# A change to a kernel

A Trainium2 kernel in Tile for eight cores. Each change is traced through the code before it is run; then its result is given, and at the end why.

## The reference

~~~python
import numpy as np
import jax
import jax.numpy as jnp
def _softmax(x, axis=-1):
    return jax.nn.softmax(x, axis=axis)
def _gelu(x):
    return jax.nn.gelu(x, approximate=True)
def _silu(x):
    return jax.nn.silu(x)
def _sigmoid(x):
    return jax.nn.sigmoid(x)
def _layernorm(x, axis=-1, eps=1e-05):
    m = jnp.mean(x, axis=axis, keepdims=True)
    v = jnp.var(x, axis=axis, keepdims=True)
    return (x - m) / jnp.sqrt(v + eps)
def _scatter_add(tgt, idx, src, axis=0):
    return tgt.at[idx].add(src)
def _segment_sum(src, seg, n):
    return jax.ops.segment_sum(src, seg, n)
kernel_name = 'mk_recurrent_d1_jaxref_r4_aa4fe6'
def setup_float32(seed: int=0):
    np.random.seed(seed)
    _w = jnp.asarray
    def _L0_attn_setup():
        import jax, jax.numpy as jnp
        import numpy as np
        D_MODEL = 512
        N_HEADS = 16
        SEQ_LEN = 512
        BATCH = 2
        BIAS_MAX = 8.0
        def alibi_bias(n_heads, seq_len, dtype):
            pos = jnp.arange(1 - seq_len, 1, dtype=dtype)
            m = jnp.arange(1, n_heads + 1, dtype=dtype) * (BIAS_MAX / n_heads)
            slopes = 1.0 / 2.0 ** m
            return pos[None, :] * slopes[:, None]
        key = jax.random.key(0)
        k1, k2, k3 = jax.random.split(key, 3)
        s = 1.0 / np.sqrt(D_MODEL)
        x = jax.random.normal(k1, (BATCH, SEQ_LEN, D_MODEL), dtype=jnp.float32)
        Wqkv = jax.random.normal(k2, (3 * D_MODEL, D_MODEL), dtype=jnp.float32) * s
        b_qkv = jnp.zeros((3 * D_MODEL,), dtype=jnp.float32)
        Wout = jax.random.normal(k3, (D_MODEL, D_MODEL), dtype=jnp.float32) * s
        b_out = jnp.zeros((D_MODEL,), dtype=jnp.float32)
        return {'x': x, 'Wqkv': Wqkv, 'b_qkv': b_qkv, 'Wout': Wout, 'b_out': b_out}
    _L0_attn_in = _L0_attn_setup()
    def _L0_ffn_setup():
        import jax, jax.numpy as jnp
        import numpy as np
        DIM = 512
        HIDDEN = 2048
        NUM_EXPERTS = 2
        BATCH, SEQ = (4, 256)
        key = jax.random.key(0)
        k1, k2, k3, k4 = jax.random.split(key, 4)
        x = jax.random.normal(k1, (BATCH, SEQ, DIM), dtype=jnp.float32)
        w_router = jax.random.normal(k2, (NUM_EXPERTS, DIM), dtype=jnp.float32) * (1.0 / np.sqrt(DIM))
        w_fc = jax.random.normal(k3, (NUM_EXPERTS, HIDDEN, DIM), dtype=jnp.float32) * (1.0 / np.sqrt(DIM))
        w_proj = jax.random.normal(k4, (NUM_EXPERTS, DIM, HIDDEN), dtype=jnp.float32) * (1.0 / np.sqrt(HIDDEN))
        return {'x': x, 'w_router': w_router, 'w_fc': w_fc, 'w_proj': w_proj}
    _L0_ffn_in = _L0_ffn_setup()
    _d = {'L0_attn_x': _L0_attn_in['x'], 'L0_attn_Wqkv': _L0_attn_in['Wqkv'], 'L0_attn_b_qkv': _L0_attn_in['b_qkv'], 'L0_attn_Wout': _L0_attn_in['Wout'], 'L0_attn_b_out': _L0_attn_in['b_out'], 'L0_ffn_w_router': _L0_ffn_in['w_router'], 'L0_ffn_w_fc': _L0_ffn_in['w_fc'], 'L0_ffn_w_proj': _L0_ffn_in['w_proj']}
    _x0 = _d['L0_attn_x']
    _d['L0_attn_x'] = jax.random.normal(jax.random.fold_in(jax.random.key(0), 1), (8, 512, 512), dtype=_x0.dtype)
    del _x0
    return _d
def reference_float32(L0_attn_x, L0_attn_Wqkv, L0_attn_b_qkv, L0_attn_Wout, L0_attn_b_out, L0_ffn_w_router, L0_ffn_w_fc, L0_ffn_w_proj):
    def _L0_attn_ref(x, Wqkv, b_qkv, Wout, b_out):
        import jax, jax.numpy as jnp
        import numpy as np
        D_MODEL = 512
        N_HEADS = 16
        SEQ_LEN = 512
        BATCH = 2
        BIAS_MAX = 8.0
        def alibi_bias(n_heads, seq_len, dtype):
            pos = jnp.arange(1 - seq_len, 1, dtype=dtype)
            m = jnp.arange(1, n_heads + 1, dtype=dtype) * (BIAS_MAX / n_heads)
            slopes = 1.0 / 2.0 ** m
            return pos[None, :] * slopes[:, None]
        B, S, D = x.shape
        H = N_HEADS
        hd = D // H
        scale = 1.0 / jnp.sqrt(jnp.asarray(hd, dtype=x.dtype))
        qkv = x @ Wqkv.T + b_qkv
        q, k, v = jnp.split(qkv, 3, axis=-1)
        q = q.reshape(B, S, H, hd)
        k = k.reshape(B, S, H, hd)
        v = v.reshape(B, S, H, hd)
        scores = jnp.einsum('bqhd,bkhd->bhqk', q, k) * scale
        bias = alibi_bias(H, S, x.dtype)
        scores = scores + bias[None, :, None, :]
        causal = jnp.tril(jnp.ones((S, S), dtype=bool))
        scores = jnp.where(causal[None, None, :, :], scores, jnp.asarray(-1000000000.0, dtype=x.dtype))
        p = jax.nn.softmax(scores, axis=-1)
        ctx = jnp.einsum('bhqk,bkhd->bqhd', p, v).reshape(B, S, D)
        return ctx @ Wout.T + b_out
    def _L0_ffn_ref(x, w_router, w_fc, w_proj):
        import jax, jax.numpy as jnp
        import numpy as np
        DIM = 512
        HIDDEN = 2048
        NUM_EXPERTS = 2
        BATCH, SEQ = (4, 256)
        bsz, seq, dim = x.shape
        num_experts = w_router.shape[0]
        x_flat = x.reshape(-1, dim)
        logits = x_flat @ w_router.T
        probs = jax.nn.softmax(logits, axis=-1)
        top_idx = jnp.argmax(probs, axis=-1)
        top_weight = jnp.take_along_axis(probs, top_idx[:, None], axis=1)[:, 0]
        h = jnp.einsum('nd,ehd->enh', x_flat, w_fc)
        a = jnp.square(jnp.where(h >= 0, h, 0.5 * h))
        expert_out = jnp.einsum('enh,edh->end', a, w_proj)
        mask = (top_idx[None, :] == jnp.arange(num_experts)[:, None]).astype(x.dtype)
        out = jnp.einsum('end,en->nd', expert_out, mask * top_weight[None, :])
        return out.reshape(bsz, seq, dim)
    x = L0_attn_x
    xn = _layernorm(x, axis=-1)
    s = _L0_attn_ref(xn, L0_attn_Wqkv, L0_attn_b_qkv, L0_attn_Wout, L0_attn_b_out)
    g = _silu(_L0_ffn_ref(xn, L0_ffn_w_router, L0_ffn_w_fc, L0_ffn_w_proj))
    x = x + s * g
    return x
_drawn_inputs = setup_float32
def setup_float32(seed=0):
    import zlib
    import numpy as np
    out = dict(_drawn_inputs(seed))
    spreads = {'L0_attn_b_qkv': (0.0, 0.1), 'L0_attn_b_out': (0.0, 0.1)}
    factors = {}
    for name, (base, spread) in spreads.items():
        noise = np.random.default_rng([zlib.crc32(name.encode()), seed]).standard_normal(out[name].shape)
        drawn = base * np.exp(spread * noise) if base else spread * noise
        out[name] = jnp.asarray(drawn.astype(out[name].dtype))
    for name, factor in factors.items():
        out[name] = (out[name] * factor).astype(out[name].dtype)
    return out
def setup_inputs():
    return {k: jnp.asarray(v).astype(jnp.bfloat16) for k, v in setup_float32(0).items()}
def reference(**inputs):
    out = reference_float32(**{k: v.astype(jnp.float32) for k, v in inputs.items()})
    return jax.tree.map(lambda v: v.astype(jnp.bfloat16), out)
~~~

## The kernel

This version passes the check below.

~~~python
import numpy as np
import concourse.bass as bass
from concourse import mybir
from concourse.kernels.custom_comms.operand import get_peer_info
from concourse.libnrt import PhysicalAddress
from concourse.replica_groups import logical_to_physical_core_id
BF = mybir.dt.bfloat16
F32 = mybir.dt.float32
F16 = mybir.dt.float16
I32 = mybir.dt.int32
ACT = mybir.ActivationFunctionType
ALU = mybir.AluOpType
AX = mybir.AxisListType
ET = mybir.EngineType
H = 16
NS = 576
def input_shard_spec():
    return {"L0_attn_x": (("core_a", "core_b", "hbm"), None, None)}
def _qwidth(h):
    return 128 if h < 2 else 256 if h < 4 else 512
def _exp_pieces():
    cols, table = {}, []
    for h in range(H):
        slope = 2.0 ** (-(h + 1) * 0.5)
        R = _qwidth(h)
        for kt in range(4):
            for a in range(0, 512, R):
                if a + R <= 128 * kt:
                    continue
                cols[h, kt, a] = len(table)
                k = 128 * kt + np.arange(128)
                table.append(slope * (k - (a + R / 2)))
    return cols, np.stack(table, 1).astype(np.float32)
EXP = {0: 0, 1: 0, 3: 1, 4: 1}
SLOT = {0: 0, 1: 128, 3: 320, 4: 448}
TBLK = {0: [0, 4], 1: [0, 1, 3, 4], 2: [0, 1, 2, 3, 4], 3: [0, 1, 2, 3, 4]}
def kernel(tc, ins, outs):
    nc = tc.nc
    x, wqkv, bqkv = ins["L0_attn_x"], ins["L0_attn_Wqkv"], ins["L0_attn_b_qkv"]
    wout, bout = ins["L0_attn_Wout"], ins["L0_attn_b_out"]
    wr, wfc, wproj = ins["L0_ffn_w_router"], ins["L0_ffn_w_fc"], ins["L0_ffn_w_proj"]
    out = outs[0]
    V, S, G, PE = nc.vector, nc.scalar, nc.gpsimd, nc.tensor
    ecols, etab = _exp_pieces()
    NE = etab.shape[1]
    p = np.arange(128)
    tok = p[:, None] + 128 * np.arange(4)[None, :]
    blk = np.stack([p, 128 + p, 256 + p % 64, 320 + p, 448 + p], 1)
    thr = np.tile(64.0 * np.arange(9)[None, :], (128, 1))
    slopes = np.tile((2.0 ** (-0.5 * np.arange(1, 17)))[None, :], (128, 1))
    f32c = np.concatenate([etab, 575.0 - tok, blk, thr, slopes, tok], 1).astype(np.float32)
    f16c = np.concatenate([np.eye(128), (p[:, None] < p[None, :])], 1).astype(np.float16)
    f32d = nc.inline_tensor(f32c, name="f32c")
    f16d = nc.inline_tensor(f16c, name="f16c")
    from contextlib import ExitStack
    with ExitStack() as st:
        cst = st.enter_context(tc.sbuf_pool(name="cst", bufs=1))
        wrk = st.enter_context(tc.sbuf_pool(name="wrk", bufs=2))
        psum = st.enter_context(tc.psum_pool(name="psum", bufs=1))
        def ps(tag, bufs, dtype=F32, shape=(128, 512)):
            return psum.tile(list(shape), dtype, name=tag, tag=tag, bufs=bufs)
        x_sb = cst.tile([128, 4, 512], BF, name="x_sb")
        for t in range(4):
            (nc.sync if t % 2 == 0 else S).dma_start(out=x_sb[:, t, :], in_=x[0, t * 128 : (t + 1) * 128, :])
        fc = cst.tile([128, f32c.shape[1]], F32, name="fc")
        hc = cst.tile([128, f16c.shape[1]], F16, name="hc")
        bqk = cst.tile([8, 128], BF, name="bqk")
        wr2 = cst.tile([2, 512], BF, name="wr2")
        brow = cst.tile([1, 1024], BF, name="brow")
        idb = cst.tile([128, 128], BF, name="idb")
        pm = cst.tile([2, 128], BF, name="pm")
        ones16 = cst.tile([128, 128], F16, name="ones16")
        onesb = cst.tile([128, 128], BF, name="onesb")
        zrow = cst.tile([64, 512], BF, name="zrow")
        sched = tc.manual_schedule(engines={ET.PE, ET.Pool, ET.SP})
        sched.__enter__()
        G.dma_start(out=wr2[:], in_=wr[:, :])
        G.dma_start(out=bqk[:], in_=bqkv[0:1024].rearrange("(t p) -> t p", p=128))
        G.memset(pm[:], 1.0)
        G.affine_select(out=pm[:], in_=pm[:], pattern=[[0, 128]], compare_op=ALU.is_ge, fill=-1.0, base=0, channel_multiplier=-1)
        G.memset(idb[:], 1.0)
        G.affine_select(out=idb[:], in_=idb[:], pattern=[[1, 128]], compare_op=ALU.is_equal, fill=0.0, base=0, channel_multiplier=-1)
        G.dma_start(out=brow[:, 0:512], in_=bqkv[1024:1536].unsqueeze(0))
        G.dma_start(out=hc[:], in_=f16d[:, :])
        G.dma_start(out=fc[:], in_=f32d[:, :])
        G.dma_start(out=brow[:, 512:1024], in_=bout[:].unsqueeze(0))
        G.memset(onesb[:], 1.0)
        G.memset(ones16[:], 1.0)
        G.memset(zrow[:], 0.0)
        ebias = fc[:, 0:NE]
        c575 = fc[:, NE : NE + 4]
        cblk = fc[:, NE + 4 : NE + 9]
        cthr = fc[:, NE + 9 : NE + 18]
        cslope = fc[:, NE + 18 : NE + 34]
        cqpos = fc[:, NE + 34 : NE + 38]
        id16 = hc[:, 0:128]
        tri16 = hc[:, 128:256]
        epst = cst.tile([128, 1], F32, name="epst")
        V.memset(epst[:], 1e-5)
        warm = cst.tile([128, 512], BF, name="warm")
        V.memset(warm[:], 0.0)
        wact = cst.tile([128, 1], F32, name="wact")
        S.activation(out=wact[:], in_=epst[:], func=ACT.Sqrt)
        woT = cst.tile([128, 4, 512], BF, name="woT")
        wfT = cst.tile([128, 2 * 4 * 2048], BF, name="wfT")
        wpT = cst.tile([128, 2 * 16 * 512], BF, name="wpT")
        xs = cst.tile([128, 4, NS], BF, name="xs")
        qT_all = cst.tile([128, 2048], BF, name="qT")
        kT_all = cst.tile([128, 2048], BF, name="kT")
        qT = [qT_all[:, g * 512 : g * 512 + 512] for g in range(4)]
        kT = [kT_all[:, g * 512 : g * 512 + 512] for g in range(4)]
        v_sb = cst.tile([128, 4, 512], BF, name="v_sb")
        s_sb = cst.tile([128, 4, 512], BF, name="s_sb")
        ctxT_all = cst.tile([128, 2048], BF, name="ctxT")
        ctxT = [ctxT_all[:, g * 512 : g * 512 + 512] for g in range(4)]
        ppT = [cst.tile([128, 512], BF, name=f"ppT{b}") for b in range(5)]
        hw = cst.tile([128, 4], F32, name="hw")
        early = late = cst
        dpool = st.enter_context(tc.tile_pool(name="dram", bufs=1, space=bass.MemoryType.DRAM))
        xs_d = dpool.tile([NS, 512], BF, name="xs_d")
        r0 = cst.tile([128, 4096], BF, name="r0", tag="r0")
        r1 = cst.tile([128, 4096], BF, name="r1", tag="r1")
        wqT = [v.rearrange("p (k n) -> p k n", k=4) for v in (r0[:, 0:2048], r0[:, 2048:4096], r1[:, 0:2048])]
        xnTa = r1[:, 2048:4096].rearrange("p (k n) -> p k n", k=4)
        for i, a, b in ((0, 128, 256), (1, 128, 256), (2, 0, 512), (0, 256, 512), (1, 256, 512), (0, 0, 128), (1, 0, 128)):
            nc.sync.dma_start_transpose(out=wqT[i][:, :, a:b], in_=wqkv[i * 512 + a : i * 512 + b, :])
        wf4 = wfT[:].rearrange("p (e k n) -> p e k n", e=2, k=4)
        wp4 = wpT[:].rearrange("p (e j n) -> p e j n", e=2, j=16)
        def load_fc(e):
            for q in range(4):
                r = slice(q * 512, q * 512 + 512)
                nc.sync.dma_start_transpose(out=wf4[:, e, :, r], in_=wfc[e, r, :])
        def load_proj(e, qs=(0, 1, 2, 3)):
            for q in qs:
                r = slice(q * 512, q * 512 + 512)
                nc.sync.dma_start_transpose(out=wp4[:, e, q * 4 : q * 4 + 4, :], in_=wproj[e, :, r])
        load_fc(0)
        xn = early.tile([128, 4, 512], BF, name="xn")
        mv = early.tile([128, 4, 2], F32, name="mv")
        rstd = early.tile([128, 4], F32, name="rstd")
        for i in range(9):
            w = ps("av", 2)
            PE.matmul(w[:], lhsT=warm[:, 0:128], rhs=warm[:], start=True, stop=True)
        wdp = ps("s", 4)
        PE.matmul(wdp[:], lhsT=pm[:], rhs=wr2[:], start=True, stop=True)
        wd = wdp[:]
        bvb = cst.tile([128, 512], BF, name="bvb")
        bob = cst.tile([128, 512], BF, name="bob")
        bqkT = cst.tile([128, 8], F32, name="bqkT")
        def bn(t):
            st6 = wrk.tile([128, 6], F32, name="st6")
            V.bn_stats(out=st6[:], in_=x_sb[:, t, :])
            V.bn_aggr(out=mv[:, t, :], in_=st6[:])
            S.activation(out=rstd[:, t : t + 1], in_=mv[:, t, 1:2], func=ACT.Sqrt, bias=epst[:])
        tps = {}
        def norm(t):
            V.reciprocal(out=rstd[:, t : t + 1], in_=rstd[:, t : t + 1])
            V.tensor_scalar(
                out=xn[:, t, :], in0=x_sb[:, t, :], scalar1=mv[:, t, 0:1], scalar2=rstd[:, t : t + 1],
                op0=ALU.subtract, op1=ALU.mult,
            )
            tps[t] = tp = ps("hp", 2, BF)
            for k in range(4):
                PE.transpose(tp[:, k * 128 : (k + 1) * 128], xn[:, t, k * 128 : (k + 1) * 128], idb[:])
            for i in range(2):
                w = ps("av", 2)
                PE.matmul(w[:], lhsT=warm[:, 0:128], rhs=warm[:], start=True, stop=True)
        def tcopy(t):
            S.copy(out=xnTa[:, :, t * 128 : (t + 1) * 128], in_=tps[t][:].rearrange("p (k q) -> p k q", k=4))
        dl = early.tile([128, 4], F32, name="dl")
        e0 = early.tile([128, 4], F16, name="e0")
        ne0 = early.tile([128, 4], F32, name="ne0")
        sc = early.tile([128, 5], F32, name="sc")
        sci = early.tile([128, 5], I32, name="sci")
        eoi = cst.tile([128, 10], I32, name="eoi")
        sc16 = early.tile([128, 4], F16, name="sc16")
        dn = early.tile([128, 1], F32, name="dn")
        with tc.manual_schedule(engines={ET.DVE, ET.Activation}):
            bn(0)
            bn(1)
            norm(0)
            bn(2)
            tcopy(0)
            norm(1)
            bn(3)
            tcopy(1)
            norm(2)
            tcopy(2)
            norm(3)
            tcopy(3)
            for t in range(4):
                junk = wrk.tile([128, 512], F32, name="th")
                V.scalar_tensor_tensor(
                    out=junk[:], in0=x_sb[:, t, :], scalar=mv[:, t, 0:1], in1=wd[:], op0=ALU.subtract, op1=ALU.mult,
                    accum_out=dl[:, t : t + 1],
                )
            S.activation(out=wact[:], in_=rstd[:, 3:4], func=ACT.Exp)
            V.tensor_tensor(out=dl[:], in0=dl[:], in1=rstd[:], op=ALU.mult)
            V.tensor_scalar(out=e0[:], in0=dl[:], scalar1=0.0, scalar2=None, op0=ALU.is_ge)
            V.tensor_scalar(out=ne0[:], in0=dl[:], scalar1=0.0, scalar2=None, op0=ALU.is_lt)
            V.tensor_tensor(out=sc[:, 0:4], in0=ne0[:], in1=c575, op=ALU.mult)
        bps = ps("av", 2, BF)
        PE.transpose(bps[:, 0:8], bqk[:], idb[0:8, 0:8])
        V.tensor_copy(out=bqkT[:], in_=bps[:, 0:8])
        bb = ps("av", 2)
        PE.matmul(bb[:], lhsT=onesb[0:1, :], rhs=brow[:, 0:512], start=True, stop=True)
        S.copy(out=bvb[:], in_=bb[:])
        def val(t):
            a = ps("av", 2)
            for k in range(4):
                PE.matmul(a[:], lhsT=xnTa[:, k, t * 128 : (t + 1) * 128], rhs=wqT[2][:, k, :], start=k == 0, stop=k == 3)
            V.tensor_tensor(out=v_sb[:, t, :], in0=a[:], in1=bvb[:], op=ALU.add)
        def qk(g, parts=(0, 1)):
            for which in parts:
                dst = (qT, kT)[which]
                a = ps("hp", 2)
                o = g * 128
                for k in range(4):
                    PE.matmul(a[:], lhsT=wqT[which][:, k, o : o + 128], rhs=xnTa[:, k, :], start=k == 0, stop=k == 3)
                bc = bqkT[:, which * 4 + g : which * 4 + g + 1]
                V.tensor_scalar(out=dst[g], in0=a[:], scalar1=bc, scalar2=None, op0=ALU.add)
        def reload_fc():
            for q in range(4):
                r = slice(q * 512, q * 512 + 512)
                nc.sync.dma_start_transpose(out=wf4[:, 0, :, r], in_=wfc[bass.ds(emid, 1), r, :].rearrange("e n k -> (e n) k"))
        def reload_proj():
            for q in range(4):
                r = slice(q * 512, q * 512 + 512)
                nc.sync.dma_start_transpose(out=wp4[:, 0, q * 4 : q * 4 + 4, :], in_=wproj[bass.ds(emid, 1), :, r].rearrange("e n k -> (e n) k"))
        scale = 32.0 ** -0.5
        fsum = cst.tile([128, 9], F32, name="fsum")
        pts = {}
        later = []
        def do_later(n):
            for f, c in later[:n]:
                f(c)
            del later[:n]
        pending = []
        def flush():
            while pending:
                pt = pending.pop()
                G.affine_select(
                    out=pt[:, :, 0:128], in_=pt[:, :, 0:128], pattern=[[0, 4], [1, 128]], compare_op=ALU.is_ge, fill=0.0,
                    base=0, channel_multiplier=-1,
                )
        def scores(g, kt):
            flush()
            q0 = 128 * kt
            pt = late.tile([128, 4, 512 - q0], BF, name=f"pt{kt}", bufs=2)
            sps = [ps("s", 4) for i in range(4)]
            for i in range(4):
                r = slice(32 * i, 32 * i + 32)
                PE.matmul(sps[i][:, q0:512], lhsT=kT[g][r, q0 : q0 + 128], rhs=qT[g][r, q0:512], start=True, stop=True)
            for i in range(4):
                h = 4 * g + i
                R = _qwidth(h)
                for a in range(0, 512, R):
                    lo, hi = max(a, q0), a + R
                    if hi <= lo:
                        continue
                    c = ecols[h, kt, a]
                    S.activation(
                        out=pt[:, i, lo - q0 : hi - q0], in_=sps[i][:, lo:hi], func=ACT.Exp, bias=ebias[:, c : c + 1], scale=scale
                    )
            pending.append(pt)
            pts[g, kt] = pt
        def av(g):
            flush()
            cp = ps("av", 2)
            dp = ps("av", 2)
            for kt in range(4):
                for i in range(4):
                    r = slice(32 * i, 32 * i + 32)
                    PE.matmul(dp[r, 128 * kt : 512], lhsT=onesb[:, 0:32], rhs=pts[g, kt][:, i, :], start=kt == 0, stop=kt == 3, tile_position=(0, 32 * i))
            for kt in range(4):
                for i in range(4):
                    h = 4 * g + i
                    r = slice(32 * i, 32 * i + 32)
                    PE.matmul(cp[r, 128 * kt : 512], lhsT=v_sb[:, kt, h * 32 : h * 32 + 32], rhs=pts[g, kt][:, i, :], start=kt == 0, stop=kt == 3, tile_position=(0, 32 * i))
            dsb = wrk.tile([128, 512], F32, name="dsb")
            csb = wrk.tile([128, 512], F32, name="csb")
            S.activation(out=dsb[:], in_=dp[:], func=ACT.Copy, accum_out=fsum[:, g : g + 1])
            S.copy(out=csb[:], in_=cp[:])
            def piece(c):
                r = slice(c * 128, c * 128 + 128)
                V.reciprocal(out=dsb[:, r], in_=dsb[:, r])
                G.tensor_tensor(out=ctxT[g][:, r], in0=csb[:, r], in1=dsb[:, r], op=ALU.mult)
            def total(c):
                junk = wrk.tile([128, 512], F32, name="csb")
                S.activation(out=junk[:], in_=dsb[:], func=ACT.Copy, accum_out=fsum[:, 4 + g : 5 + g])
            later.extend((piece, c) for c in range(4))
            later.append((total, 0))
        def exact_attention():
            iok = wrk.tile([128, 512], F32, name="th")
            G.iota(iok[:], pattern=[[1, 512]], base=0, channel_multiplier=0, allow_small_or_imprecise_dtypes=True)
            with tc.For_i(0, 4, 1) as g:
                kst = wrk.tile([128, 512], BF, name="lr", tag="lr")
                V.tensor_copy(out=kst[:], in_=kT_all[:, bass.ds(g * 512, 512)])
                vst = wrk.tile([128, 4, 128], BF, name="lm", tag="lm")
                V.tensor_copy(out=vst[:], in_=v_sb[:, :, bass.ds(g * 128, 128)])
                slp = wrk.tile([128, 4], F32, name="slp")
                V.tensor_copy(out=slp[:], in_=cslope[:, bass.ds(g * 4, 4)])
                with tc.For_i(0, 4, 1) as qt:
                    qst = wrk.tile([128, 128], BF, name="qst")
                    V.tensor_copy(out=qst[:], in_=qT_all[:, bass.ds(g * 512 + qt * 128, 128)])
                    qp = wrk.tile([128, 1], F32, name="qp")
                    V.tensor_copy(out=qp[:], in_=cqpos[:, bass.ds(qt, 1)])
                    cp = ps("av", 2)
                    for i in range(4):
                        r = slice(32 * i, 32 * i + 32)
                        sp = ps("s", 4)
                        PE.matmul(sp[:], lhsT=qst[r, :], rhs=kst[r, :], start=True, stop=True)
                        bt = wrk.tile([128, 512], F32, name="dsb")
                        V.tensor_scalar(out=bt[:], in0=iok[:], scalar1=qp[:], scalar2=-1e30, op0=ALU.is_gt, op1=ALU.mult)
                        V.scalar_tensor_tensor(out=bt[:], in0=iok[:], scalar=slp[:, i : i + 1], in1=bt[:], op0=ALU.mult, op1=ALU.add)
                        V.scalar_tensor_tensor(out=bt[:], in0=sp[:], scalar=scale, in1=bt[:], op0=ALU.mult, op1=ALU.add)
                        nm = wrk.tile([128, 1], F32, name="nm")
                        V.tensor_reduce(out=nm[:], in_=bt[:], axis=AX.X, op=ALU.max)
                        V.tensor_scalar(out=nm[:], in0=nm[:], scalar1=-1.0, scalar2=None, op0=ALU.mult)
                        den = wrk.tile([128, 1], F32, name="den")
                        S.activation(out=bt[:], in_=bt[:], func=ACT.Exp, bias=nm[:], accum_out=den[:])
                        V.reciprocal(out=den[:], in_=den[:])
                        pn = wrk.tile([128, 512], BF, name="u")
                        V.tensor_scalar(out=pn[:], in0=bt[:], scalar1=den[:], scalar2=None, op0=ALU.mult)
                        tp = ps("hp", 2, BF)
                        for kt in range(4):
                            PE.transpose(tp[:, kt * 128 : kt * 128 + 128], pn[:, kt * 128 : kt * 128 + 128], idb[:])
                        pT = wrk.tile([128, 512], BF, name="pT")
                        S.copy(out=pT[:], in_=tp[:])
                        for kt in range(4):
                            PE.matmul(
                                cp[r, 0:128], lhsT=vst[:, kt, r], rhs=pT[:, kt * 128 : kt * 128 + 128],
                                start=kt == 0, stop=kt == 3, tile_position=(0, 32 * i),
                            )
                    V.tensor_copy(out=ctxT_all[:, bass.ds(g * 512 + qt * 128, 128)], in_=cp[:, 0:128])
        def outproj(t):
            a = ps("s", 4)
            for g in range(4):
                PE.matmul(a[:], lhsT=ctxT[g][:, t * 128 : (t + 1) * 128], rhs=woT[:, g, :], start=g == 0, stop=g == 3)
            V.tensor_tensor(out=s_sb[:, t, :], in0=a[:], in1=bob[:], op=ALU.add)
            V.tensor_scalar(out=s_sb[:, t, :], in0=s_sb[:, t, :], scalar1=hw[:, t : t + 1], scalar2=None, op0=ALU.mult)
        def slots():
            rp = ps("av", 2)
            for t in range(4):
                for tt in range(t + 1):
                    PE.matmul(
                        rp[:, t : t + 1], lhsT=tri16 if tt == t else ones16[:], rhs=e0[:, tt : tt + 1], start=tt == 0, stop=tt == t
                    )
            for tt in range(4):
                PE.matmul(rp[:, 4:5], lhsT=ones16[:], rhs=e0[:, tt : tt + 1], start=tt == 0, stop=tt == 3)
            V.tensor_tensor(out=sc[:, 0:4], in0=sc[:, 0:4], in1=rp[:, 0:4], op=ALU.add)
            V.tensor_tensor(out=sc[:, 4:5], in0=cblk[:, 0:1], in1=rp[:, 4:5], op=ALU.add)
            V.tensor_copy(out=sci[:], in_=sc[:])
            eo = early.tile([128, 9], F32, name="eo")
            V.tensor_scalar(out=eo[:], in0=cthr, scalar1=rp[:, 4:5], scalar2=8192.0, op0=ALU.is_ge, op1=ALU.mult)
            V.tensor_copy(out=eoi[:, 0:9], in_=eo[:])
            V.tensor_scalar(out=eoi[:, 9:10], in0=cthr[:, 4:5], scalar1=rp[:, 4:5], scalar2=None, op0=ALU.is_ge)
            V.tensor_scalar(out=dn[:], in0=rp[:, 4:5], scalar1=256.0, scalar2=None, op0=ALU.subtract)
            V.tensor_tensor(out=dn[:], in0=dn[:], in1=dn[:], op=ALU.mult)
            V.tensor_scalar(out=fsum[:, 8:9], in0=dn[:], scalar1=4096.5, scalar2=1e30, op0=ALU.is_gt, op1=ALU.mult)
            V.tensor_copy(out=sc16[:], in_=sc[:, 0:4])
            scat = []
            for t in range(5):
                scat.append(G.indirect_dma_start(
                    out=xs_d[:, :], out_offset=bass.IndirectOffsetOnAxis(ap=sci[0 : 128 if t < 4 else 64, t : t + 1], axis=0),
                    in_=xn[:, t, :] if t < 4 else zrow[0:64, :], in_offset=None,
                ))
            for i in range(5):
                for j in range(i):
                    tc.declare_no_dep(scat[i].ins, scat[j].ins, reason="every slot is written once")
        with tc.manual_schedule(engines={ET.DVE}):
            qk(1, (0,))
            slots()
            qk(1, (1,))
        val(0)
        scores(1, 0)
        val(1)
        val(2)
        scores(1, 1)
        qk(2)
        scores(1, 2)
        val(3)
        scores(1, 3)
        qk(3)
        scores(2, 0)
        qk(0)
        av(1)
        scores(2, 1)
        load_proj(0, (0,))
        nc.sync.dma_start_transpose(out=xs[:, :, :], in_=xs_d[:, :])
        load_proj(0, (1, 2, 3))
        load_fc(1)
        load_proj(1)
        nc.sync.dma_start_transpose(out=woT[:, :, :], in_=wout[:, :])
        emid = nc.values_load(
            eoi[0:1, 9:10], engines=[ET.SP], min_val=0, max_val=1, skip_runtime_bounds_check_because="a comparison result",
        )
        scb = early.tile([128, 4, 128], F16, name="scb")
        G.tensor_copy(out=scb[:], in_=sc16[:].unsqueeze(2).to_broadcast([128, 4, 128]))
        def unpermuter():
            ab = early.tile([128, 4], F32, name="ab")
            V.tensor_scalar(out=ab[:], in0=dl[:], scalar1=-1.0, scalar2=None, op0=ALU.mult)
            V.tensor_tensor(out=ab[:], in0=ab[:], in1=dl[:], op=ALU.min)
            S.activation(out=ab[:], in_=ab[:], func=ACT.Exp)
            V.tensor_scalar(out=ab[:], in0=ab[:], scalar1=2.0, scalar2=2.0, op0=ALU.mult, op1=ALU.add)
            V.reciprocal(out=hw[:], in_=ab[:])
            bb = ps("av", 2)
            PE.matmul(bb[:], lhsT=onesb[0:1, :], rhs=brow[:, 512:1024], start=True, stop=True)
            S.copy(out=bob[:], in_=bb[:])
            srp = ps("av", 2)
            for t in range(4):
                PE.matmul(srp[:, t * 128 : (t + 1) * 128], lhsT=scb[:, t, :], rhs=id16, start=True, stop=True)
            srow = early.tile([128, 512], F16, name="srow")
            V.tensor_copy(out=srow[:], in_=srp[:])
            for b in range(5):
                V.tensor_scalar(out=ppT[b][:], in0=srow[:], scalar1=cblk[:, b : b + 1], scalar2=None, op0=ALU.is_equal)
        big = cst
        recv = []
        for i in range(4):
            rt = cst.tile([128, 4096 if i < 2 else 3584], BF, name=f"r{i}", tag=f"r{i}")[:, 0:3584]
            recv.append(rt.rearrange("p (r d) -> p r d", r=7) if i < 2 else rt.rearrange("p (r t d) -> p r t d", r=7, t=2))
        ysb, asb, yps = {}, {}, {}
        y_all = late.tile([128, 5 * 512], BF, name="y_all")
        for b in range(5):
            ysb[b] = y_all[:, b * 512 : b * 512 + 512]
        def fcg(b, jg):
            if jg == 0:
                asb[b] = late.tile([128, 16, 128], BF, name="a_sb", bufs=2)
            hp = ps("hp", 2)
            for jj in range(4):
                j = jg * 4 + jj
                for k in range(4):
                    PE.matmul(
                        hp[:, jj * 128 : (jj + 1) * 128], lhsT=wf4[:, EXP[b], k, j * 128 : (j + 1) * 128],
                        rhs=xs[:, k, SLOT[b] : SLOT[b] + 128], start=k == 0, stop=k == 3,
                    )
            hv = hp[:].rearrange("p (j q) -> p j q", j=4)
            lr = wrk.tile([128, 4, 128], BF, name="lr")
            lm = wrk.tile([128, 4, 128], BF, name="lm")
            if b == 3 or jg % 2:
                S.activation(out=lr[:], in_=hv, func=ACT.Abs, scale=0.5)
            else:
                V.tensor_scalar(out=lr[:], in0=hv, scalar1=0.5, scalar2=None, op0=ALU.mult)
            V.tensor_tensor(out=lm[:], in0=hv, in1=lr[:], op=ALU.max)
            G.tensor_tensor(out=asb[b][:, jg * 4 : jg * 4 + 4, :], in0=lm[:], in1=lm[:], op=ALU.mult)
        def proj(b, j0, j1):
            if j0 == 0:
                yps[b] = ps("av", 2)
            yp = yps[b]
            do_later(3)
            for j in range(j0, j1):
                PE.matmul(yp[:], lhsT=asb[b][:, j, :], rhs=wp4[:, EXP[b], j, :], start=j == 0, stop=j == 15)
            if j1 == 16:
                V.tensor_copy(out=ysb[b][:], in_=yp[:])
        def mid_fc(m):
            hp = ps("hp", 2)
            for k in range(4):
                for q in range(2):
                    PE.matmul(
                        hp[64 * q : 64 * q + 64, :], lhsT=xs[:, k, 256:320], rhs=wf4[:, 0, k, (2 * m + q) * 512 : (2 * m + q + 1) * 512],
                        start=k == 0, stop=k == 3, tile_position=(0, 64 * q),
                    )
            lr = wrk.tile([128, 512], BF, name="lr")
            lm = wrk.tile([128, 512], BF, name="lm")
            S.activation(out=lr[:], in_=hp[:], func=ACT.Abs, scale=0.5)
            V.tensor_tensor(out=lm[:], in0=hp[:], in1=lr[:], op=ALU.max)
            G.tensor_tensor(out=a2m[:, m, :], in0=lm[:], in1=lm[:], op=ALU.mult)
        def mid_turn():
            tp = ps("hp", 2, BF, (128, 1024))
            for m in range(2):
                for c in range(4):
                    o = (m * 4 + c) * 128
                    PE.transpose(tp[:, o : o + 128], a2m[:, m, c * 128 : c * 128 + 128], idb[:])
            S.copy(out=atm, in_=tp[:])
        a2m = xn[:, 0:2, :]
        atm = xn[:, 2:4, :].rearrange("p a b -> p (a b)")
        def mid_proj(c0, c1):
            yp = ps("av", 2)
            for n in range(8):
                m, c = divmod(n, 4)
                for q in range(2):
                    PE.matmul(
                        yp[64 * q : 64 * q + 64, 0 : c1 - c0], lhsT=atm[:, n * 128 + q * 64 : n * 128 + q * 64 + 64],
                        rhs=wp4[:, 0, (2 * m + q) * 4 + c, c0:c1], start=n == 0, stop=n == 7, tile_position=(0, 64 * q),
                    )
            if c0 == 256:
                S.copy(out=ysb[2][:, c0:c1], in_=yp[:, 0 : c1 - c0])
            else:
                V.tensor_copy(out=ysb[2][:, c0:c1], in_=yp[:, 0 : c1 - c0])
        def exact_experts():
            load_fc(0)
            load_proj(0)
            with tc.For_i(0, 2, 1) as u, tc.For_i(0, 2, 1) as v:
                ycs = bass.ds(u * 1536 + v * 512, 512)
                V.memset(y_all[:, ycs], 0.0)
                for w in range(2):
                    eh = wrk.tile([128, 1], I32, name="eh")
                    V.tensor_copy(out=eh[:], in_=eoi[:, bass.ds(u * 5 + v * 2 + w, 1)])
                    eo = nc.values_load(
                        eh[0:1, 0:1], engines=[ET.PE], min_val=0, max_val=8192,
                        skip_runtime_bounds_check_because="a comparison result times 8192",
                    )
                    xh = wrk.tile([128, 4, 64], BF, name="u")
                    V.tensor_copy(out=xh[:], in_=xs[:, :, bass.ds(u * 320 + v * 128 + w * 64, 64)])
                    a = late.tile([128, 16, 128], BF, name="a_sb", bufs=2)
                    G.memset(a[:], 0.0)
                    with tc.For_i(0, 16, 1) as j:
                        hp = ps("hp", 2)
                        hv = hp[:, 0:64]
                        for k in range(4):
                            PE.matmul(hv, lhsT=wfT[:, bass.ds(eo + (j * 128 + k * 2048), 128)], rhs=xh[:, k, :], start=k == 0, stop=k == 3)
                        lr = wrk.tile([128, 64], BF, name="lr")
                        lm = wrk.tile([128, 64], BF, name="lm")
                        S.activation(out=lr[:], in_=hv, func=ACT.Abs, scale=0.5)
                        V.tensor_tensor(out=lm[:], in0=hv, in1=lr[:], op=ALU.max)
                        af = a[:].rearrange("p j q -> p (j q)")
                        G.tensor_tensor(out=af[:, bass.ds(j * 128 + w * 64, 64)], in0=lm[:], in1=lm[:], op=ALU.mult)
                    yf = ps("av", 2)
                    for j in range(16):
                        PE.matmul(yf[:], lhsT=a[:, j, :], rhs=wpT[:, bass.ds(eo + j * 512, 512)], start=j == 0, stop=j == 15)
                    V.tensor_tensor(out=y_all[:, ycs], in0=yf[:], in1=y_all[:, ycs], op=ALU.add)
        ot = {}
        def gate(gp, t, c0, c1, o):
            n = c1 - c0
            th = wrk.tile([128, 512], F32, name="th")
            S.activation(out=th[:, 0:n], in_=gp[:, c0:c1], func=ACT.Tanh, scale=hw[:, t : t + 1])
            u = wrk.tile([128, 512], BF, name="u")
            V.scalar_tensor_tensor(out=u[:, 0:n], in0=th[:, 0:n], scalar=1.0, in1=gp[:, c0:c1], op0=ALU.add, op1=ALU.mult)
            V.tensor_tensor(out=u[:, 0:n], in0=u[:, 0:n], in1=s_sb[:, t, c0:c1], op=ALU.mult)
            V.tensor_tensor(out=o, in0=u[:, 0:n], in1=x_sb[:, t, c0:c1], op=ALU.add)
        def unperm(gp, t, blocks, first, last, c0=0, c1=512):
            for n, b in enumerate(blocks):
                PE.matmul(
                    gp[:, c0:c1], lhsT=ppT[b][:, t * 128 : (t + 1) * 128], rhs=ysb[b][:, c0:c1],
                    start=first and n == 0, stop=last and n == len(blocks) - 1,
                )
        def combine(t):
            gp = ps("s", 4)
            unperm(gp, t, TBLK[t], True, True)
            ot[t] = late.tile([128, 512], BF, name=f"o{t}")
            gate(gp, t, 0, 512, ot[t][:])
        dsched = tc.manual_schedule(engines={ET.DVE})
        dsched.__enter__()
        fcg(0, 0)
        fcg(0, 1)
        scores(2, 2)
        fcg(0, 2)
        fcg(0, 3)
        scores(2, 3)
        proj(0, 0, 8)
        scores(3, 0)
        proj(0, 8, 16)
        fcg(1, 0)
        scores(3, 1)
        fcg(1, 1)
        av(2)
        scores(3, 2)
        fcg(1, 2)
        fcg(1, 3)
        unpermuter()
        scores(3, 3)
        proj(1, 0, 8)
        scores(0, 0)
        proj(1, 8, 16)
        reload_fc()
        reload_proj()
        fcg(4, 0)
        scores(0, 1)
        av(3)
        fcg(4, 1)
        fcg(4, 2)
        scores(0, 2)
        fcg(4, 3)
        proj(4, 0, 8)
        scores(0, 3)
        proj(4, 8, 16)
        flush()
        fcg(3, 0)
        fcg(3, 1)
        av(0)
        pid = nc.sync.partition_id()
        with tc.collective(replica_groups=[list(range(8))], shared_outs=recv, sems=4) as cc:
            def send(i):
                for arm in tc.SwitchCoreId([ET.Pool], n=128):
                    rank = arm.logical % 8
                    base = arm.logical - rank
                    if rank == 0:
                        total = 0
                        for r in range(1, 8):
                            src = PhysicalAddress.from_phys(logical_to_physical_core_id(base + r, arm.node_id_4), node_id=arm.node_id_4)
                            total += bin(get_peer_info(src, arm.pa).peer_dma_mask).count("1")
                        cc.wait_entry_barrier(synchronizes=[recv[i]])
                        cc.wait_inc(cc.sems[i], total, acquire=[recv[i]])
                    else:
                        dst = PhysicalAddress.from_phys(logical_to_physical_core_id(base, arm.node_id_4), node_id=arm.node_id_4)
                        pi = get_peer_info(arm.pa, dst)
                        cc.remote_dma(
                            recv[i][:, rank - 1], ot[i][:], remote_sem=cc.sems[i], pid=pi.peer_pid,
                            routing_id=pi.peer_routing_id, dma_engine_mask=pi.peer_dma_mask,
                        )
            def store(i):
                with tc.If(pid == 0):
                    if i < 2:
                        ts = slice(i * 128, (i + 1) * 128)
                        nc.sync.dma_start(out=out[0, ts, :], in_=ot[i][:])
                        nc.sync.dma_start(out=out[1:8, ts, :].rearrange("r p d -> p r d"), in_=recv[i])
                    else:
                        cs = slice(256 * (i - 2), 256 * (i - 1))
                        nc.sync.dma_start(out=out[0, 256:512, cs].rearrange("(t p) d -> p t d", p=128), in_=ot[i][:])
                        for t in (2, 3):
                            nc.sync.dma_start(out=out[1:8, t * 128 : t * 128 + 128, cs].rearrange("r p d -> p r d"), in_=recv[i][:, :, t - 2, :])
            fcg(3, 2)
            do_later(1)
            fcg(3, 3)
            do_later(1)
            mid_fc(0)
            do_later(1)
            mid_fc(1)
            do_later(2)
            proj(3, 0, 8)
            mid_turn()
            do_later(len(later))
            fok = cst.tile([128, 9], F32, name="fok")
            fcnt = cst.tile([128, 1], F32, name="fcnt")
            V.tensor_scalar(out=fok[:], in0=fsum[:], scalar1=1e25, scalar2=0.0, op0=ALU.is_lt, op1=ALU.add, accum_out=fcnt[:])
            fc16 = cst.tile([128, 2], F16, name="fc16")
            V.tensor_copy(out=fc16[:, 0:1], in_=fcnt[:])
            V.tensor_tensor(out=fc16[:, 1:2], in0=fcnt[:], in1=fok[:, 8:9], op=ALU.subtract)
            fp = ps("s", 4)
            PE.matmul(fp[:, 0:2], lhsT=ones16[:], rhs=fc16[:], start=True, stop=True)
            flag = cst.tile([128, 2], I32, name="flag")
            V.tensor_copy(out=flag[:], in_=fp[:, 0:2])
            proj(3, 8, 16)
            good = nc.values_load(
                flag[0:1, 0:1], min_val=0, max_val=1152, skip_runtime_bounds_check_because="a count of at most 1152",
            )
            with tc.If(good < 1152):
                exact_experts()
                sane = nc.values_load(
                    flag[0:1, 1:2], min_val=0, max_val=1024, skip_runtime_bounds_check_because="a count of at most 1024",
                )
                with tc.If(sane < 1024):
                    exact_attention()
            outproj(0)
            outproj(1)
            combine(0)
            outproj(2)
            send(0)
            outproj(3)
            combine(1)
            store(0)
            send(1)
            gp = {(t, c0): ps("s", 4) for c0 in (0, 256) for t in (2, 3)}
            for c0 in (0, 256):
                for t in (2, 3):
                    unperm(gp[t, c0], t, (0, 1, 3, 4), True, False, c0, c0 + 256)
            store(1)
            for i, c0, c1 in ((2, 0, 256), (3, 256, 512)):
                ot[i] = late.tile([128, 2, 256], BF, name=f"o{i}")
            def last(i, c0, c1):
                for t in (2, 3):
                    unperm(gp[t, c0], t, (2,), False, True, c0, c1)
                    gate(gp[t, c0], t, c0, c1, ot[i][:, t - 2, :])
            mid_proj(0, 256)
            mid_proj(256, 512)
            last(2, 0, 256)
            send(2)
            last(3, 256, 512)
            send(3)
            store(2)
            store(3)
        dsched.__exit__(None, None, None)
        sched.__exit__(None, None, None)
~~~

## The check

Each version is built for the chip and then run in the instruction-level simulator with its race detector on. The run must end, and the outputs must be finite and agree with the reference within bounds. A version can fail by a data race, a semaphore race, a deadlock, NaN or inf, wrong values, a read of memory that it has not written, or a refusal by the build. The simulator fills memory that was never written with NaN and refuses most reads of bytes that still belong to an earlier tile. Tile gives a tile its slot at its first write; tiles of one tag take their slots in the order in which the code first writes them, while other ready work may be reordered; a deadlock over slots is found when the kernel is built.

## Change 1, to the kernel above

~~~diff
--- before.py
+++ after.py
@@ -488,8 +488,21 @@
             else:
                 V.tensor_copy(out=ysb[2][:, c0:c1], in_=yp[:, 0 : c1 - c0])
         def exact_experts():
-            load_fc(0)
-            load_proj(0)
+            with tc.For_i(0, 16, 1) as j:
+                for proj_w in (False, True):
+                    wn = wrk.tile([128, 4, 128], BF, name="lm")
+                    if proj_w:
+                        src = wproj[0, :, bass.ds(j * 128, 128)].rearrange("(c p) n -> p c n", p=128)
+                    else:
+                        src = wfc[0, bass.ds(j * 128, 128), :].rearrange("p (c n) -> p c n", c=4)
+                    nc.sync.dma_start(out=wn[:], in_=src)
+                    tp = ps("hp", 2, BF)
+                    for c in range(4):
+                        PE.transpose(tp[:, c * 128 : c * 128 + 128], wn[:, c, :], idb[:])
+                    if proj_w:
+                        S.copy(out=wpT[:, bass.ds(j * 512, 512)], in_=tp[:])
+                    else:
+                        S.copy(out=wf4[:, 0, :, bass.ds(j * 128, 128)], in_=tp[:].rearrange("p (c n) -> p c n", c=4))
             with tc.For_i(0, 2, 1) as u, tc.For_i(0, 2, 1) as v:
                 ycs = bass.ds(u * 1536 + v * 512, 512)
                 V.memset(y_all[:, ycs], 0.0)
@@ -519,6 +532,11 @@
                     for j in range(16):
                         PE.matmul(yf[:], lhsT=a[:, j, :], rhs=wpT[:, bass.ds(eo + j * 512, 512)], start=j == 0, stop=j == 15)
                     V.tensor_tensor(out=y_all[:, ycs], in0=yf[:], in1=y_all[:, ycs], op=ALU.add)
+            eo = nc.values_load(
+                eoi[0:1, 4:5], engines=[ET.DVE], min_val=0, max_val=8192,
+                skip_runtime_bounds_check_because="a comparison result times 8192",
+            )
+            V.tensor_copy(out=wpT[:, 0:8192], in_=wpT[:, bass.ds(eo, 8192)])
         ot = {}
         def gate(gp, t, c0, c1, o):
             n = c1 - c0
@@ -632,14 +650,14 @@
             V.tensor_copy(out=flag[:], in_=fp[:, 0:2])
             proj(3, 8, 16)
             good = nc.values_load(
-                flag[0:1, 0:1], min_val=0, max_val=1152, skip_runtime_bounds_check_because="a count of at most 1152",
+                flag[0:1, 0:1], min_val=0, max_val=1153, skip_runtime_bounds_check_because="a count of at most 1152",
             )
-            with tc.If(good < 1152):
+            with tc.If(good < 1153):
                 exact_experts()
                 sane = nc.values_load(
                     flag[0:1, 1:2], min_val=0, max_val=1024, skip_runtime_bounds_check_because="a count of at most 1024",
                 )
-                with tc.If(sane < 1024):
+                with tc.If(sane < 1025):
                     exact_attention()
             outproj(0)
             outproj(1)
~~~

### Trace

1. The diff, hunk by hunk.
- `exact_experts` head: `load_fc(0)` and `load_proj(0)` (eight SP transposing DMAs) become a 16-trip loop. Each trip has two plain SP DMAs into `wn` (tag `lm`, `[128,4,128]` BF), eight PE transposes into `hp` banks, and two ACT copies into `wpT` and `wf4[:, 0]`.
- `exact_experts` tail: a DVE register load of `eoi[0:1, 4:5]`, then a DVE copy `wpT[:, 0:8192]` from `wpT[:, bass.ds(eo, 8192)]`.
- Conditions: `good < 1153` with `max_val=1153`, and `sane < 1025` with `max_val=1024`.

2. Conditions. `fok` has nine 0/1 columns, so `fcnt` is at most 9, and the ones matmul over 128 rows gives at most 1152. `good < 1153` is therefore always true. `fcnt - fok[:, 8:9]` is at most 8, so `sane` is at most 1024 and `sane < 1025` is always true. Every core now runs both fallbacks. That is wrong only if a fallback computes something else than the fast path. Whether the builder handles a condition settled by `max_val=1024` in some special way is not shown. Read as an ordinary register comparison it takes the branch.

3. Weight layout, fc half. `wn[p,c,n] = wfc[0, 128j+p, 128c+n]`. The transpose gives `tp[n, 128c+p]`, and ACT stores it at `wf4[n, 0, c, 128j+p]`. `fcg` reads `wf4[:, e, k, j*128:...]` with partition n as model dimension 128k+n, so the layout agrees. Trips j=0, 7, 15 write columns 0–127, 896–1023 and 1920–2047. All 2048 are covered.

4. Weight layout, proj half. `"(c p) n -> p c n"` gives `wn[p,c,n] = wproj[0, 128c+p, 128j+n]`, and the transpose gives `tp[n, 128c+p]`. It lands at `wpT[n, 512j + d]` with d=128c+p. `proj` reads `wp4[:, e, j, :]` as hidden 128j+n by d, which matches. j=15 ends at column 8192, the edge of slot 0.

5. Legality. The DMAs carry no transpose or cast (BF to BF), and each run is 128 elements or more. `tp` is BF for a BF transpose, as the Trainium skill's PSUM page requires (a transpose writes its input dtype). Each block has unit step and even length, so its word pairs stay aligned. Four 256-byte blocks fill 1 KiB of one bank. ACT reads PSUM and writes SBUF. `wn` has exactly the `lm` shape, so space does not grow.

6. Can slots block? Each trip first-writes two `lm` and two `hp` tiles, with two slots each. The readers are PE for `wn` and ACT for `tp`, both inside the same pass. Earlier `lm` readers are Pool squares and earlier `hp` readers are the `mid_fc` and `mid_turn` ACT/DVE operations; all stand before the `If` in program order and none waits on anything inside it. No cycle forms.

7. Ordering of overwritten weights. `mid_fc` and earlier reads of `wf4[:, 0]`, and the `reload_proj` writes of `wp4[:, 0]`, are tile accesses traced before the branch, so Tile orders the ACT writes after them. The expert loop reads `wfT` and `wpT` at dynamic columns; these are tile accesses too, traced after the weight loop, so Tile orders them after its writes.

8. Expert loop values. For u=0, v=1, w=1, `xs` starts at 192 and `eoi` index is 3 (threshold 192). For u=1, v=0, w=0 they are 320 and 5 (threshold 320); the last trip has 512 and 8. Each 64-slot block has one expert or zero rows, because 64 zero rows separate the two groups. The largest `wfT` end is 8192+1920+6144+128 = 16384, in bounds. `a` is cleared by Pool and then half filled; two products are added over a zeroed `y_all` part. `max(h, |h|/2)` squared matches the reference. Blocks 0, 1, 3, 4 are rewritten, while block 2 is left alone.

9. Does block 2 survive? `mid_fc` used expert `emid` before the branch, and `mid_turn` stored the activation in `xn`, which no fallback touches. `mid_proj` runs after the branch and reads `wp4[:, 0]`, into which the new loop put expert 0. With n0 at most 256, `eoi[:, 9]` is 1 and expert 1 is needed. The tail fixes this: column 4 is threshold 256 by the same `is_ge`, times 8192, so `eo` is 8192 and expert 1 is copied down. With n0 above 256, `eo` is 0 and expert 0 stays. The suspicion closes on `V.tensor_copy(out=wpT[:, 0:8192], in_=wpT[:, bass.ds(eo, 8192)])`.

10. Is that copy safe over itself? At `eo=0` source and destination coincide element for element; at 8192 they are disjoint. The Trainium skill's VectorE page warns of a partial overlap under two-port modes, where port 1 overwrites what port 0 has yet to read. Neither value gives a partial overlap: at zero each port rewrites its own bytes. The end is 16384, in bounds. `eoi` was written in `slots()`.

11. `exact_attention`, now run. Bias is `slope*k`, which differs from the reference `slope*(k-511)` by a row constant that softmax cancels. Keys with k > q get -1e30 and `nm` is a finite row maximum, so `exp` gives 0 there and `den` is at least 1. The i-th head uses rows 32i of `qst` and `kst`, its own `sp` bank, and quadrant 32i of `cp`. Each quadrant opens with `start` at kt=0 and closes before the next; start clears only its quadrant's bits, as the PSUM page states. All four quadrants of 128 columns are written before the DVE copy. g=0, qt=0 fills columns 0–127; g=3, qt=3 fills 1920–2047.

12. Unwritten memory. `iok` is written by iota before the loops; `slp`, `qp`, `kst`, `vst` are copied at each trip; `ctxT_all` keeps finite contents and is fully replaced. `outproj` follows the branch and reads the tracked tile. No NaN source appears.

13. Collective neighbours. The removed blocks were transposing DMAs inside the collective region, where the hang page warns against remote writes arriving during a transpose. The new loads are plain, so that exposure shrinks. Sends still follow the branch; rank 0 enters its barrier after its own branch and waits on the same totals. Loop semaphores are Tile's own, and `cc.sems` is untouched in the loops.

14. Weighing. No fault follows from the printed lines. The riskiest access is `mid_proj` reading slot 0 of `wpT` after it has been reloaded with expert 0, closed by the tail copy in step 9. Residual risk lies in the builder's treatment of `sane < 1025` and in the long fallback on all cores. The forecast is a pass with slower execution.

Verdict before the run: it passes the check (chance of passing: 77 in 100).

### Result

The version passed the check.

## Why change 1 passed

A near version gave wrong values:

~~~text
AssertionError: relative error 3.417038e-02 > 2e-2
assert 0.0341703786420624 < 0.02
~~~

From that version to this one:

~~~diff
--- before.py
+++ after.py
@@ -533,4 +533,9 @@
                         PE.matmul(yf[:], lhsT=a[:, j, :], rhs=wpT[:, bass.ds(eo + j * 512, 512)], start=j == 0, stop=j == 15)
                     V.tensor_tensor(out=y_all[:, ycs], in0=yf[:], in1=y_all[:, ycs], op=ALU.add)
+            eo = nc.values_load(
+                eoi[0:1, 4:5], engines=[ET.DVE], min_val=0, max_val=8192,
+                skip_runtime_bounds_check_because="a comparison result times 8192",
+            )
+            V.tensor_copy(out=wpT[:, 0:8192], in_=wpT[:, bass.ds(eo, 8192)])
         ot = {}
         def gate(gp, t, c0, c1, o):
~~~

Both conditions now always hold: `flag` counts reach at most 1152 and 1024, against 1153 and 1025. The fallback therefore runs on every core. Its new first loop writes expert 0 into the first 8192 columns of `wpT`, the slot where `reload_proj` had put expert `emid`. After the branch, `mid_proj` still reads `wp4[:, 0, ...]` for block 2, which `exact_experts` never recomputes; its activations came from `mid_fc` before the branch, with `emid`.

The line that keeps this right is `V.tensor_copy(out=wpT[:, 0:8192], in_=wpT[:, bass.ds(eo, 8192)])`. Column 4 of `eoi` holds the comparison behind `emid`, times 8192, so `eo` is 8192 exactly when expert 1 is due. At 0 the copy rewrites itself; at 8192 the ranges are disjoint.

The near version lacks only this load and copy, and gave relative error 3.417038e-02 against 2e-2. Likely at least one core has fewer than 256 expert-0 tokens, so its block 2 met the wrong projection. The deciding rule is in the code: a reused slot must hold the expert its next reader expects. The kernel before the change overwrites the slot too, by `load_proj(0)`; what protected it was likely the untaken `good < 1152` branch. That branch taken there is not run.

On a chip. No chip run of this version is shown, and a pass in the simulator leaves that open.

The trace in hindsight. The forecast was right, and step 9 decided it: it named the overwritten slot, the late reader `mid_proj` and the restoring copy, which the near run confirms. Step 13 is loose in "waits on the same totals": `cc.wait_inc` executes nothing by default and holds no engine; here this core's later accesses of `recv[i]`, as in `store(i)`, and the end of the kernel wait for the count. The other counts hold on recount: 1152, 1024, 16384, thresholds 192, 320 and 512, columns 1920 to 2047. Step 2 left open how the builder treats `sane < 1025`; the pass settles that it is accepted here. Step 14's doubt about the long fallback is settled for the simulator.

To carry over. When a change forces a rarely taken fallback that reloads a shared weight slot, list every reader of that slot after the join, and check that the slot again holds what each of them expects.
